# A change to a kernel

A Trainium2 kernel in raw Bass. Each change is traced through the code before it is run; then its result is given, and at the end why.

## The inputs

From the reference program:

~~~python
kernel_name = 'mk_adaln_d1_jaxref_r2_35e9e3'
~~~

The reference program's inputs, by name, type and shape:

~~~text
L0_attn_x: float32 [4, 2048, 512]
L0_attn_Wq: float32 [512, 512]
L0_attn_bq: float32 [512]
L0_attn_Wk: float32 [512, 512]
L0_attn_bk: float32 [512]
L0_attn_Wv: float32 [512, 512]
L0_attn_bv: float32 [512]
L0_attn_Wo: float32 [512, 512]
L0_attn_bo: float32 [512]
L0_ffn_weight: float32 [512, 512]
L0_ffn_bias: float32 [512]
L0_c: float32 [4, 512]
L0_wmod: float32 [512, 3072]
~~~

## The kernel

This version passes the check below. Parts that the changes do not touch are left out, as marked.

~~~python
from contextlib import ExitStack
import concourse.bass as bass
from concourse import mybir
def adaln_block(nc, x, wq, wk, wv, wo, wffn, wmod, c_t, bq_t, bk_t, bv_t, bo, bffn, out):
    f32 = mybir.dt.float32
    f32r = mybir.dt.float32r
    fp8 = mybir.dt.float8e4
    ALU = mybir.AluOpType
    ACT = mybir.ActivationFunctionType
    AX = mybir.AxisListType.X
    P = 128
    NB, S, D = x.shape
    KB = D // P
    TT = 4
    CT = TT * P
    CB = S // CT
    NCH = NB * CB
    BLK = 32
    NBLK = D // BLK
    LN_EPS = 1e-5
    ATT_EPS = 1e-6
    AMAX_TO_S64 = 64.0 / 7.5
    S64_MIN = 64.0 * 1e-30
    X_CAP = 2.0 ** 60
    LN_EXP_SET = "natural_log_exp_and_others"
    GELU_SET = "gelu_apprx_tanh_and_others"
    K_, V_, Q_ = range(3)
# ... lines 28 to 35 left out
    rows_dram = nc.dram_tensor("mod_rows", (NB, 5, D), f32, kind="Internal").ap()
    ctx = ExitStack()
    with ctx:
        def sb(name, shape, dt=f32):
            return ctx.enter_context(nc.sbuf_tensor(name, shape, dt))
        def sem(name):
            return ctx.enter_context(nc.semaphore(name))
# ... lines 43 to 98 left out
        qkv_ps = [ctx.enter_context(nc.psum_tensor(f"qkv_ps{i}", [P, CT], f32)) for i in range(3)]
        ta_ps = [ctx.enter_context(nc.psum_tensor(f"ta_ps{i}", [P, CT], f32)) for i in range(2)]
        tx_ps = ctx.enter_context(nc.psum_tensor("tx_ps", [P, CT], f32))
        o_ps = [ctx.enter_context(nc.psum_tensor(f"o_ps{i}", [P, D], f32)) for i in range(2)]
        WD_BANKS = [tx_ps, *o_ps, tx_ps]
        OUT_BANKS = [*qkv_ps, ta_ps[0]]
        SAW_BANKS = [*o_ps, tx_ps]
        SAW_ROOM = (h2[:, 0], h2[:, 1], ysc)
        MOD_ROWS = (GA, GB, SB, CB1)
        MOD_ROOM = ((2, q_ring[:, 1]), (5, q_ring[:, 2]), (3, ltb), (4, q_ring[:, 1]))
# ... lines 109 to 139 left out
        START = 1
        r1_ok, ulo_ok, o_done, x2_ok, xt_done, xlo_ok, f_done, y_ok, fin_ok = from_start = [
            sem(s) for s in ("r1_ok", "ulo_ok", "o_done", "x2_ok", "xt_done", "xlo_ok", "f_done", "y_ok", "fin_ok")]
        block = ctx.enter_context(nc.Block())
        slot = lambda j: j & 1
        flat = "p k t -> p (k t)"
        passed = {e: sem(f"passed_{name}") for name, e in
                  (("sp", nc.sync), ("pool", nc.gpsimd), ("dve", nc.vector), ("act", nc.scalar))}
        def wait_apart(eng, s, value):
            eng.wait_ge(s, value)
            eng.sem_inc(passed[eng], 1)
        @block.sync
        def _(sp):
            def load_xa(j):
                wait_apart(sp, t_done, KB * (j + 1))
                sp.dma_start(xa[:, :, :], x_v[(j + 1) & (NCH - 1)]).then_inc(xa_ld, 16)
            def load_xb(i, t):
                sp.wait_ge(x2_ok, START + (TT * i + t - 1 if t >= 2 else TT * i))
                sp.dma_start(xb[:, t % 2, :], x_v[i][:, t, :]).then_inc(xb_ld[t % 2], 16)
            def store(i, t, gs):
                sp.wait_ge(fin_ok, START + TT * i + t + 1)
                sp.dma_start(out_v[i][:, t, :], xg[:, gs, t, :]).then_inc(out_st[t], 16)
            def load_rows(n):
                sp.wait_ge(fin_ok, START + TT * CB * n)
                sp.dma_start(rows[:, :, :], rows_dram[bass.ds(n, 1), :, :].rearrange("a r d -> a (r d)").to_broadcast([P, 5 * D])
                             ).then_inc(rows_ld, 16)
# ... lines 166 to 176 left out
            def load_wmod(m):
                grp, room = MOD_ROOM[m]
                sp.dma_start(room[:, :, :], wmod_v[grp]).then_inc(wmod_ld[grp], 16)
# ... lines 180 to 223 left out
        def _(pe):
            def product(psum, parts, start=True, stop=True):
                for m, (a, b) in enumerate(parts):
                    last = pe.matmul(psum, a, b, start=start and m == 0, stop=stop and m == len(parts) - 1)
                return last
            def split3(a_hi, a_lo, b_hi, b_lo):
                return [(a_hi, b_hi), (a_lo, b_hi), (a_hi, b_lo)]
            def transpose_a(j, kb):
                if kb == 0:
                    pe.wait_ge(xn_ok, TT * (j + 1))
                if not (isinstance(j, int) and j == 0 and kb < 2):
                    pe.wait_ge(hlo_ok, KB * j + kb - 1)
                for t in range(TT):
                    last = pe.transpose(ta_ps[kb % 2][:, t * P:(t + 1) * P], xa[:, t, kb * P:(kb + 1) * P], ident[:, :])
                last.then_inc(t_done, 1)
            def qkv(j, fb, which, hs=0):
                if not (isinstance(j, int) and j == 0 and fb == 0):
                    pe.wait_ge((k_ok, v_ok, q_ok)[which], KB * j + fb)
                f = slice(fb * P, (fb + 1) * P)
                for kb in range(KB):
                    if fb == 0 and which == K_:
                        pe.wait_ge(hhi_ok, KB * j + kb + 1)
                        pe.wait_ge(hlo_ok, KB * j + kb + 1)
                    last = product(qkv_ps[which][:, :], split3(w_hi[:, which, kb, f], w_lo[:, which, kb, f],
                                                               hu_hi[:, hs, kb, :], hu_lo[:, hs, kb, :]),
                                   start=kb == 0, stop=kb == KB - 1)
                last.then_inc(mm_done, 1)
            def attn_out(i, t, banks):
                if t == 0:
                    pe.wait_ge(uhi_ok, KB * (i + 1))
                    pe.wait_ge(ulo_ok, START + KB * (i + 1))
                k = slice(t * P, (t + 1) * P)
                product(banks[t][:, :],
                        [p for kb in range(KB) for p in split3(u_hi[:, kb, k], u_lo[:, kb, k],
                                                               wo_hi[:, kb, :], wo_lo[:, kb, :])]
                        + [(sel[:, :], bo_rows[:, :])]).then_inc(o_done, 1)
            def transpose_x(i, t):
                pe.wait_ge(xd_ok, TT * i + t + 1)
                pe.wait_ge(xlo_ok, START + TT * i + t)
                for kb in range(KB):
                    last = pe.transpose(tx_ps[:, kb * P:(kb + 1) * P], h2[:, t % 2, kb * P:(kb + 1) * P], ident[:, :])
                last.then_inc(xt_done, 1)
            def ffn(i, t):
                pe.wait_ge(xhi_ok, TT * i + t + 1)
                pe.wait_ge(xlo_ok, START + TT * i + t + 1)
                product(o_ps[t % 2][:, :],
                        [p for kb in range(KB) for p in split3(xd_hi[:, t % 2, kb, :], xd_lo[:, t % 2, kb, :],
                                                               wd_hi[:, kb, :], wd_lo[:, kb, :])]).then_inc(f_done, 1)
            def mod_row(psum, wm):
                for kb in range(KB):
                    last = pe.matmul(psum[0:NB, :], st[:, kb, :], wm[:, kb, :], start=kb == 0, stop=kb == KB - 1)
                return last
            def row_to_columns(m):
                for ob in range(KB):
                    col = (m * KB + ob) * NB
                    last = pe.transpose(tx_ps[:, col:col + NB], h2[0:NB, m, ob * P:(ob + 1) * P], ident[0:NB, 0:NB])
                last.then_inc(col_ok, 1)
            def late_row(m):
                grp, room = MOD_ROOM[m]
                pe.wait_ge(wmod_ld[grp], 16)
                if m >= 2:
                    pe.wait_ge(row_cp, m - 1)
                mod_row(o_ps[m % 2], room).then_inc(row_ok, 1)
# ... lines 287 to 323 left out
                            last = pe.transpose(ta_ps[0][:, col:col + 2 * NB],
                                                SAW_ROOM[which][0:2 * NB, ob * P:(ob + 1) * P],
                                                ident[0:2 * NB, 0:2 * NB])
                    last.then_inc(bias_ok, 1)
                late_row(fb)
                if fb == KB - 2:
                    pe.wait_ge(bias_cp, 6)
                    transpose_a(1, 0)
                    transpose_a(1, 1)
            pe.wait_ge(wd_q, 5 * TT)
            pe.wait_ge(row_cp, KB)
            for kb in range(KB):
                if kb == 3:
                    pe.wait_ge(wd_lo_ok, 1)
                for t in range(TT):
                    last = pe.transpose(WD_BANKS[kb][:, t * P:(t + 1) * P], g[:, t, kb * P:(kb + 1) * P], ident[:, :])
                last.then_inc(wd_t, 1)
            with nc.tensor.Fori(1, CB) as j:
                for fb in range(KB):
                    for which in (K_, V_, Q_):
                        if fb == KB - 1 and which == Q_:
                            transpose_a(j + 1, 2)
                            transpose_a(j + 1, 3)
                        qkv(j, fb, which, slot(j))
                    if fb == KB - 2:
                        transpose_a(j + 1, 0)
                        transpose_a(j + 1, 1)
            pe.wait_ge(wd_lo_ok, KB)
            pe.wait_ge(wo_hi_ok, 1)
            pe.wait_ge(wo_lo_ok, 1)
            pe.wait_ge(bo_lo_ok, 1)
            pe.wait_ge(sel_ok, 3)
            with nc.tensor.Fori(1, NB) as n:
                with nc.tensor.Fori(0, CB) as c:
                    j = n * CB + c
                    i = j - CB
                    def attn(t):
                        if t < 2:
                            pe.wait_ge(y_ok, START + (TT * i + t - 1 if t else TT * i))
                        else:
                            pe.wait_ge(gelu_ok, TT * i + t - 1)
                        attn_out(i, t, o_ps * 2)
                    def ffn_(t):
                        if t < 2:
                            pe.wait_ge(gelu_ok, TT * i + t + 3)
                        else:
                            pe.wait_ge(y_ok, START + TT * i + t - 1)
                        ffn(i, t)
                    for fb in range(2):
                        for which in (K_, V_, Q_):
                            qkv(j, fb, which)
                    for t in range(TT):
                        attn(t)
                    qkv(j, 2, K_)
                    qkv(j, 2, V_)
                    transpose_x(i, 0)
                    qkv(j, 2, Q_)
                    ffn_(0)
                    transpose_x(i, 1)
                    qkv(j, 3, K_)
                    ffn_(1)
                    transpose_x(i, 2)
                    qkv(j, 3, V_)
                    transpose_x(i, 3)
                    transpose_a(j + 1, 0)
                    transpose_a(j + 1, 1)
                    qkv(j, 3, Q_)
                    ffn_(2)
                    transpose_a(j + 1, 2)
                    transpose_a(j + 1, 3)
                    ffn_(3)
            pe.wait_ge(k_ok, KB * NCH)
            pe.wait_ge(v_ok, KB * NCH)
            pe.wait_ge(q_ok, KB * NCH)
            pe.wait_ge(hlo_ok, KB * (NCH + 1))
            def out(i, t):
                if not (isinstance(i, int) and i == NCH - CB):
                    pe.wait_ge(gelu_ok, TT * (i - 1) + t + 1)
                attn_out(i, t, OUT_BANKS)
            def back(i, t):
                pe.wait_ge(y_ok, START + (TT * i + t - 1))
                ffn(i, t)
            for t in range(TT):
                out(NCH - CB, t)
            transpose_x(NCH - CB, 0)
            with nc.tensor.Fori(NCH - CB, NCH - 1) as i:
                back(i, 0)
                transpose_x(i, 1)
                back(i, 1)
                transpose_x(i, 2)
                back(i, 2)
                out(i + 1, 0)
                transpose_x(i, 3)
                out(i + 1, 1)
                back(i, 3)
                out(i + 1, 2)
                out(i + 1, 3)
                transpose_x(i + 1, 0)
            back(NCH - 1, 0)
            for t in range(1, TT):
                transpose_x(NCH - 1, t)
                back(NCH - 1, t)
        @block.scalar
        def _(act):
            def h_high(j, kb, hs=0, free=None):
                act.wait_ge(t_done, KB * j + kb + 1)
                if kb == 0:
                    if free is not None:
                        act.wait_ge(mm_done, free)
                    act.wait_ge(ca_ok, j + 1)
                nc.scalar.activation(hu_hi[:, hs, kb, :], ta_ps[kb % 2][:, :], ACT.Identity,
                                     scale=ca_cur[:, kb:kb + 1]).then_inc(hhi_ok, 1)
            def exp_of(j, fb, which):
                e, bias, used, done = ((ek, BK, v_ok, ek_e) if which == K_ else (eq, BQ, q_ok, eq_e))
                act.wait_ge(mm_done, 3 * (KB * j + fb) + (1 if which == K_ else 3))
                if isinstance(j, int) and j == 0 and fb == 0:
                    act.wait_ge(bcur_ok, 1)
                else:
                    act.wait_ge(used, KB * j + fb)
                nc.scalar.activation(e[:, :], qkv_ps[which][:, :], ACT.Exp,
                                     bias=b_cur[:, bias, fb:fb + 1]).then_inc(done, 1)
                act.wait_ge(done, 3 * (KB * j + fb) + 1)
                nc.scalar.activation(e[:, :], e[:, :], ACT.Relu, bias=1.0, scale=-1.0).then_inc(done, 1)
                act.wait_ge(done, 3 * (KB * j + fb) + 2)
                nc.scalar.activation(e[:, :], e[:, :], ACT.Identity, bias=1.0, scale=-1.0).then_inc(done, 1)
            def log_x(i, c, fb):
                act.wait_ge(x_ok, KB * i + fb + 1)
                act.wait_ge(r1_ok, START + (KB * i + fb - 1 if fb else KB * i))
                nc.scalar.activation(lt[:, fb % 2, :], q_ring[:, c, fb, :], ACT.Ln, bias=1.0).then_inc(ln_ok, 1)
            def first_recip(i, fb):
                act.wait_ge(ln_ok, KB * i + fb + 1)
                nc.scalar.activation(lt[:, fb % 2, :], lt[:, fb % 2, :], ACT.Exp, scale=-1.0).then_inc(r0_ok, 1)
            def u_high(i, fb, n, u=None):
                u = tb[:, fb % 2, :] if u is None else u
                if fb == 0:
                    act.wait_ge(o_done, START + TT * i)
                    act.wait_ge(kv_s, 6 * (n + 1))
                wait_apart(act, u_ok, KB * i + fb + 1)
                nc.scalar.activation(u_hi[:, fb, :], u, ACT.Identity,
                                     scale=na[:, fb:fb + 1]).then_inc(uhi_ok, 1)
            def gelu(i, t, gs, bank, stored):
                act.wait_ge(o_done, START + TT * i + t + 1)
                act.wait_ge(out_st[t], 16 * (START + stored))
                nc.scalar.activation(xg[:, gs, t, :], bank[:, :], ACT.Gelu_apprx_tanh).then_inc(gelu_ok, 1)
            def xd_high(i, t):
                act.wait_ge(xt_done, START + TT * i + t + 1)
                act.wait_ge(f_done, START + (TT * i + t - 1 if t else TT * i))
                nc.scalar.activation(xd_hi[:, t % 2, :, :].rearrange(flat), tx_ps[:, :],
                                     ACT.Identity).then_inc(xhi_ok, 1)
            def a_only(j):
                first = isinstance(j, int)
                for fb in range(KB):
                    exp_of(j, fb, K_)
                    if fb == KB - 1:
                        h_high(j + 1, 2, slot(j + 1))
                        h_high(j + 1, 3, slot(j + 1))
                    exp_of(j, fb, Q_)
                    if fb == KB - 2:
                        h_high(j + 1, 0, slot(j + 1), None if first else 3 * KB * j)
                        h_high(j + 1, 1, slot(j + 1))
            nc.scalar.preload_act_table_set(LN_EXP_SET)
            act.wait_ge(c_ld, 16)
            nc.scalar.activation(sg[:, 0, :, :], ct[:, :, :], ACT.Exp, scale=-1.0).then_inc(silu_e, 1)
            def w_high(i):
                act.wait_ge(w_ld[i], 16)
                nc.scalar.activation(w_hi[:, i, :, :], q_ring[:, i, :, :], ACT.Identity).then_inc(w_hi_ok, 1)
            w_high(0)
            for kb in range(KB):
                h_high(0, kb)
            w_high(1)
            w_high(2)
            act.wait_ge(bo_ld, 16)
            nc.scalar.activation(bo_rows[:, :], xb[0:64, 1, :], ACT.Identity).then_inc(bo_hi_ok, 1)
            a_only(0)
            for kb in range(KB):
                act.wait_ge(wd_t, kb + 1)
                nc.scalar.activation(wd_hi[:, kb, :], WD_BANKS[kb][:, :], ACT.Identity).then_inc(wd_hi_ok, 1)
            act.wait_ge(wo_ld, 16)
            nc.scalar.activation(wo_hi[:, :, :], q_ring[:, 3, :, :], ACT.Identity).then_inc(wo_hi_ok, 1)
            with nc.scalar.Fori(1, CB) as j:
                a_only(j)
            with nc.scalar.Fori(1, NB) as n:
                act.wait_ge(bcur_ok, n + 1)
                with nc.scalar.Fori(0, CB) as c:
                    j = n * CB + c
                    i = j - CB
                    log_x(i, c, 0)
                    log_x(i, c, 1)
                    first_recip(i, 0)
                    first_recip(i, 1)
                    exp_of(j, 0, K_)
                    log_x(i, c, 2)
                    first_recip(i, 2)
                    u_high(i, 0, n - 1)
                    log_x(i, c, 3)
                    first_recip(i, 3)
                    u_high(i, 1, n - 1)
                    exp_of(j, 0, Q_)
                    u_high(i, 2, n - 1)
                    exp_of(j, 1, K_)
                    u_high(i, 3, n - 1)
                    exp_of(j, 1, Q_)
                    nc.scalar.preload_act_table_set(GELU_SET)
                    for t in range(TT):
                        gelu(i, t, 1, o_ps[t % 2], i)
                    nc.scalar.preload_act_table_set(LN_EXP_SET)
                    exp_of(j, 2, K_)
                    xd_high(i, 0)
                    exp_of(j, 2, Q_)
                    xd_high(i, 1)
                    exp_of(j, 3, K_)
                    xd_high(i, 2)
                    xd_high(i, 3)
                    h_high(j + 1, 0, 0, 3 * KB * (j + 1))
                    h_high(j + 1, 1)
                    exp_of(j, 3, Q_)
                    h_high(j + 1, 2)
                    h_high(j + 1, 3)
            def gelu_(i, t):
                gelu(i, t, slot(i), OUT_BANKS[t], i - 1)
            def u_high_(i, c, fb):
                u_high(i, fb, NB - 1, q_ring[:, c, fb, :])
            i = NCH - CB
            log_x(i, 0, 0)
            first_recip(i, 0)
            log_x(i, 0, 1)
            first_recip(i, 1)
            log_x(i, 0, 2)
            first_recip(i, 2)
            u_high_(i, 0, 0)
            log_x(i, 0, 3)
            first_recip(i, 3)
            u_high_(i, 0, 1)
            u_high_(i, 0, 2)
            u_high_(i, 0, 3)
            nc.scalar.preload_act_table_set(GELU_SET)
            act.wait_ge(t_done, KB * (NCH + 1))
            for t in range(TT):
                gelu_(i, t)
            nc.scalar.preload_act_table_set(LN_EXP_SET)
            with nc.scalar.Fori(0, CB - 1) as c:
                i = c + (NCH - CB)
                log_x(i + 1, c + 1, 0)
                log_x(i + 1, c + 1, 1)
                first_recip(i + 1, 0)
                first_recip(i + 1, 1)
                xd_high(i, 0)
                log_x(i + 1, c + 1, 2)
                first_recip(i + 1, 2)
                xd_high(i, 1)
                u_high_(i + 1, c + 1, 0)
                log_x(i + 1, c + 1, 3)
                first_recip(i + 1, 3)
                u_high_(i + 1, c + 1, 1)
                u_high_(i + 1, c + 1, 2)
                xd_high(i, 2)
                u_high_(i + 1, c + 1, 3)
                nc.scalar.preload_act_table_set(GELU_SET)
                gelu_(i + 1, 0)
                xd_high(i, 3)
                gelu_(i + 1, 1)
                gelu_(i + 1, 2)
                gelu_(i + 1, 3)
                nc.scalar.preload_act_table_set(LN_EXP_SET)
            for t in range(TT):
                xd_high(NCH - 1, t)
        @block.gpsimd
        def _(pool):
            def rstd_a(j):
                wait_apart(pool, sta_ok, 5 * (j + 1))
                nc.gpsimd.tensor_scalar(vea[:, :], mva[:, :, 1], LN_EPS, None, ALU.add).then_inc(rsa_ok, 1)
                pool.wait_ge(rsa_ok, 2 * j + 1)
                nc.gpsimd.tensor_tensor(rsa[:, :], vea[:, :], mhalf[:, :], ALU.pow).then_inc(rsa_ok, 1)
            def u_of(i, c, fb, u=None):
                u = tb[:, fb % 2, :] if u is None else u
                wait_apart(pool, r1_ok, START + KB * i + fb + 1)
                nc.gpsimd.tensor_tensor(u, q_ring[:, c, fb, :], tb[:, fb % 2, :],
                                        ALU.mult).then_inc(u_ok, 1)
            def gate(i, t, n, gs):
                if t == 0:
                    pool.wait_ge(rows_ld, 16 * (n + 1))
                wait_apart(pool, gelu_ok, TT * i + t + 1)
                nc.gpsimd.tensor_tensor(xg[:, gs, t, :], xg[:, gs, t, :], rows[:, GA, :], ALU.mult).then_inc(gg_ok, 1)
            def rstd_b(i, t):
                s = TT * i + t
                wait_apart(pool, stb_ok, 2 * s + 2)
                nc.gpsimd.tensor_scalar(veb[:, t:t + 1], mvb[:, t, 1:2], LN_EPS, None, ALU.add).then_inc(rsb_ok, 1)
                pool.wait_ge(rsb_ok, 2 * s + 1)
                nc.gpsimd.tensor_tensor(rsb[:, t:t + 1], veb[:, t:t + 1], mhalf[:, 0:1], ALU.pow).then_inc(rsb_ok, 1)
            def dequant(i, t):
                s = TT * i + t
                wait_apart(pool, qn, 6 * s + 6)
                nc.gpsimd.tensor_tensor(h2[:, t % 2, :].rearrange("p (b e) -> p b e", e=BLK),
                                        y8[:, t % 2, :].rearrange("p (b e) -> p b e", e=BLK),
                                        s64[:, t, :].unsqueeze(2).to_broadcast([P, NBLK, BLK]),
                                        ALU.mult).then_inc(xd_ok, 1)
            def add_bias(i, t, gs):
                wait_apart(pool, qn, 6 * (TT * i + t) + 6)
                nc.gpsimd.tensor_tensor(xg[:, gs, t, :], xg[:, gs, t, :], rows[:, GBB, :], ALU.add).then_inc(x2b_ok, 1)
            def final(i, t, gs):
                s = TT * i + t
                pool.wait_ge(y_ok, START + s + 1)
                wait_apart(pool, x2b_ok, s + 1)
                nc.gpsimd.tensor_tensor(xg[:, gs, t, :], xg[:, gs, t, :], ysc[:, :], ALU.add).then_inc(fin_ok, 1)
            nc.gpsimd.memset(ident[:, :], 0.0).then_inc(ident_ok, 1)
            nc.gpsimd.memset(mhalf[:, :], -0.5).then_inc(mhalf_ok, 1)
            pool.wait_ge(ident_ok, 1)
            nc.gpsimd.affine_select(out=ident[:, :], in_=ident[:, :], compare_op=ALU.not_equal, fill=1.0, base=0,
                                    pattern=[[-1, P]], channel_multiplier=1).then_inc(ident_ok, 1)
            for s in from_start:
                pool.sem_inc(s, START)
            for s in out_st:
                pool.sem_inc(s, 16 * START)
            pool.wait_ge(mhalf_ok, 1)
            rstd_a(0)
            rstd_a(1)
            with nc.gpsimd.Fori(1, CB) as j:
                rstd_a(j + 1)
            with nc.gpsimd.Fori(1, NB) as n:
                with nc.gpsimd.Fori(0, CB) as c:
                    j = n * CB + c
                    i = j - CB
                    for fb in range(KB):
                        u_of(i, c, fb)
                    gate(i, 0, n - 1, 1)
                    rstd_a(j + 1)
                    gate(i, 1, n - 1, 1)
                    rstd_b(i, 0)
                    gate(i, 2, n - 1, 1)
                    rstd_b(i, 1)
                    gate(i, 3, n - 1, 1)
                    dequant(i, 0)
                    rstd_b(i, 2)
                    add_bias(i, 0, 1)
                    dequant(i, 1)
                    rstd_b(i, 3)
                    add_bias(i, 1, 1)
                    dequant(i, 2)
                    final(i, 0, 1)
                    add_bias(i, 2, 1)
                    dequant(i, 3)
                    final(i, 1, 1)
                    add_bias(i, 3, 1)
                    final(i, 2, 1)
                    final(i, 3, 1)
            def u_of_(i, c, fb):
                u_of(i, c, fb, q_ring[:, c, fb, :])
            def gate_(i, t):
                gate(i, t, NB - 1, slot(i))
            i = NCH - CB
            for fb in range(KB):
                u_of_(i, 0, fb)
            gate_(i, 0)
            gate_(i, 1)
            rstd_b(i, 0)
            gate_(i, 2)
            rstd_b(i, 1)
            gate_(i, 3)
            dequant(i, 0)
            with nc.gpsimd.Fori(0, CB - 1) as c:
                i = c + (NCH - CB)
                gs = slot(i)
                add_bias(i, 0, gs)
                dequant(i, 1)
                rstd_b(i, 2)
                u_of_(i + 1, c + 1, 0)
                final(i, 0, gs)
                add_bias(i, 1, gs)
                u_of_(i + 1, c + 1, 1)
                rstd_b(i, 3)
                dequant(i, 2)
                u_of_(i + 1, c + 1, 2)
                final(i, 1, gs)
                u_of_(i + 1, c + 1, 3)
                add_bias(i, 2, gs)
                dequant(i, 3)
                final(i, 2, gs)
                gate_(i + 1, 0)
                add_bias(i, 3, gs)
                rstd_b(i + 1, 0)
                gate_(i + 1, 1)
                rstd_b(i + 1, 1)
                final(i, 3, gs)
                dequant(i + 1, 0)
                gate_(i + 1, 2)
                gate_(i + 1, 3)
            i, gs = NCH - 1, slot(NCH - 1)
            add_bias(i, 0, gs)
            dequant(i, 1)
            rstd_b(i, 2)
            add_bias(i, 1, gs)
            final(i, 0, gs)
            rstd_b(i, 3)
            dequant(i, 2)
            add_bias(i, 2, gs)
            final(i, 1, gs)
            dequant(i, 3)
            add_bias(i, 3, gs)
            final(i, 2, gs)
            final(i, 3, gs)
        @block.vector
        def _(dve):
            def stats_a(j):
                dve.wait_ge(xa_ld, 16 * (j + 1))
                for t in range(TT):
                    last = nc.vector.bn_stats(st6a[:, t, :], xa[:, t, :])
                last.then_inc(sta_ok, 1)
                wait_apart(dve, sta_ok, 5 * j + 1)
                for t in range(TT):
                    nc.vector.bn_aggr(mva[:, t, :], st6a[:, t, :]).then_inc(sta_ok, 1)
            def norm_a(j):
                dve.wait_ge(rsa_ok, 2 * (j + 1))
                dve.wait_ge(sta_ok, 5 * (j + 1))
                for t in range(TT):
                    nc.vector.tensor_scalar(xa[:, t, :], xa[:, t, :], mva[:, t, 0:1], rsa[:, t:t + 1],
                                            ALU.subtract, ALU.mult).then_inc(xn_ok, 1)
            def ca_now(j):
                if not (isinstance(j, int) and j == 0):
                    dve.wait_ge(hlo_ok, KB * j)
                nc.vector.tensor_copy(ca_cur[:, :], ca1[:, j & (NCH - 1), :]).then_inc(ca_ok, 1)
            def h_low(j, kb, hs=0):
                dve.wait_ge(hhi_ok, KB * j + kb + 1)
                nc.vector.scalar_tensor_tensor(out=hu_lo[:, hs, kb, :], in0=ta_ps[kb % 2][:, :], scalar=ca_cur[:, kb:kb + 1],
                                               in1=hu_hi[:, hs, kb, :].bitcast(f32), op0=ALU.mult,
                                               op1=ALU.subtract).then_inc(hlo_ok, 1)
            def k_of(j, fb, c):
                dve.wait_ge(ek_e, 3 * (KB * j + fb) + 3)
                nc.vector.scalar_tensor_tensor(out=ek[:, :], in0=qkv_ps[K_][:, :], scalar=b_cur[:, BK1, fb:fb + 1],
                                               in1=ek[:, :], op0=ALU.add, op1=ALU.max,
                                               accum_out=k_acc[:, fb, bass.ds(c, 1)]).then_inc(k_ok, 1)
            def v_of(j, fb, c):
                dve.wait_ge(mm_done, 3 * (KB * j + fb) + 2)
                dve.wait_ge(k_ok, KB * j + fb + 1)
                nc.vector.scalar_tensor_tensor(out=ek[:, :], in0=qkv_ps[V_][:, :], scalar=b_cur[:, BV, fb:fb + 1],
                                               in1=ek[:, :], op0=ALU.add, op1=ALU.mult,
                                               accum_out=kv_acc[:, fb, bass.ds(c, 1)]).then_inc(v_ok, 1)
            def q_of(j, fb, c, i=None):
                dve.wait_ge(eq_e, 3 * (KB * j + fb) + 3)
                if i is not None:
                    dve.wait_ge(u_ok, KB * i + fb + 1)
                nc.vector.scalar_tensor_tensor(out=q_ring[:, c, fb, :], in0=qkv_ps[Q_][:, :],
                                               scalar=b_cur[:, BQ1, fb:fb + 1], in1=eq[:, :],
                                               op0=ALU.add, op1=ALU.max).then_inc(q_ok, 1)
            def batch_sums(n):
                b = 6 * n
                dve.wait_ge(k_ok, KB * CB * (n + 1))
                dve.wait_ge(v_ok, KB * CB * (n + 1))
                nc.vector.tensor_reduce(ks[:, :], k_acc[:, :, :], AX, ALU.add).then_inc(kv_s, 1)
                nc.vector.tensor_reduce(kv[:, :], kv_acc[:, :, :], AX, ALU.add).then_inc(kv_s, 1)
                dve.wait_ge(kv_s, b + 2)
                nc.vector.tensor_scalar(kse[:, :], ks[:, :], 1.0 / ATT_EPS, None, ALU.mult).then_inc(kv_s, 1)
                nc.vector.tensor_scalar(kmx[:, :], ks[:, :], 1e-37, None, ALU.max).then_inc(kv_s, 1)
                dve.wait_ge(kv_s, b + 4)
                nc.vector.reciprocal(rk[:, :], kmx[:, :]).then_inc(kv_s, 1)
                dve.wait_ge(kv_s, b + 5)
                nc.vector.scalar_tensor_tensor(out=na[:, :], in0=kv[:, :], scalar=-1.0, in1=rk[:, :],
                                               op0=ALU.mult, op1=ALU.mult).then_inc(kv_s, 1)
            def x_of(i, c, fb):
                dve.wait_ge(q_ok, KB * i + fb + 1)
                nc.vector.tensor_scalar(q_ring[:, c, fb, :], q_ring[:, c, fb, :], kse[:, fb:fb + 1], X_CAP,
                                        ALU.mult, ALU.min).then_inc(x_ok, 1)
            def newton_a(i, c, fb, freed):
                dve.wait_ge(r0_ok, KB * i + fb + 1)
                dve.wait_ge(*freed)
                nc.vector.scalar_tensor_tensor(out=tb[:, fb % 2, :], in0=q_ring[:, c, fb, :], scalar=1.0,
                                               in1=lt[:, fb % 2, :], op0=ALU.add, op1=ALU.mult).then_inc(t_ok, 1)
            def newton_b(i, fb):
                dve.wait_ge(t_ok, KB * i + fb + 1)
                nc.vector.scalar_tensor_tensor(out=tb[:, fb % 2, :], in0=tb[:, fb % 2, :], scalar=2.0,
                                               in1=lt[:, fb % 2, :], op0=ALU.subtract, op1=ALU.mult).then_inc(r1_ok, 1)
            def newton(i, c, fb):
                s = KB * i + fb
                newton_a(i, c, fb, (ulo_ok, START + (s - 1 if fb else s)))
                newton_b(i, fb)
            def u_low(i, fb, u=None):
                u = tb[:, fb % 2, :] if u is None else u
                dve.wait_ge(uhi_ok, KB * i + fb + 1)
                nc.vector.scalar_tensor_tensor(out=u_lo[:, fb, :], in0=u, scalar=na[:, fb:fb + 1],
                                               in1=u_hi[:, fb, :].bitcast(f32), op0=ALU.mult,
                                               op1=ALU.subtract).then_inc(ulo_ok, 1)
            def x2_add(i, t, gs=1):
                dve.wait_ge(gg_ok, TT * i + t + 1)
                dve.wait_ge(xb_ld[t % 2], 32 * i + 16 * (t // 2 + 1))
                nc.vector.tensor_tensor(xg[:, gs, t, :], xg[:, gs, t, :], xb[:, t % 2, :], ALU.add).then_inc(x2_ok, 1)
            def x2_stats(i, t, gs=1):
                wait_apart(dve, x2_ok, START + TT * i + t + 1)
                nc.vector.bn_stats(st6b[:, t, :], xg[:, gs, t, :]).then_inc(stb_ok, 1)
            def x2_aggr(i, t):
                wait_apart(dve, stb_ok, 2 * (TT * i + t) + 1)
                nc.vector.bn_aggr(mvb[:, t, :], st6b[:, t, :]).then_inc(stb_ok, 1)
            def h_blocks(t):
                return h2[:, t % 2, :].rearrange("p (b e) -> p b e", e=BLK)
            def q_centre(i, t, gs=1):
                s = TT * i + t
                dve.wait_ge(stb_ok, 2 * s + 2)
                dve.wait_ge(xt_done, START + (s - 1 if t else s))
                nc.vector.scalar_tensor_tensor(out=h2[:, t % 2, :], in0=xg[:, gs, t, :], scalar=mvb[:, t, 0:1],
                                               in1=rows[:, CB1, :], op0=ALU.subtract, op1=ALU.mult).then_inc(qn, 1)
            def q_adaln(i, t):
                s = TT * i + t
                dve.wait_ge(rsb_ok, 2 * s + 2)
                dve.wait_ge(qn, 6 * s + 1)
                nc.vector.scalar_tensor_tensor(out=h2[:, t % 2, :], in0=h2[:, t % 2, :], scalar=rsb[:, t:t + 1],
                                               in1=rows[:, SB, :], op0=ALU.mult, op1=ALU.add).then_inc(qn, 1)
            def q_amax(i, t):
                dve.wait_ge(qn, 6 * (TT * i + t) + 2)
                nc.vector.tensor_reduce(amax[:, t, :], h_blocks(t), AX, ALU.max,
                                        apply_absolute_value=True).then_inc(qn, 1)
            def q_scale(i, t):
                dve.wait_ge(qn, 6 * (TT * i + t) + 3)
                nc.vector.tensor_scalar(s64[:, t, :], amax[:, t, :], AMAX_TO_S64, S64_MIN, ALU.mult,
                                        ALU.max).then_inc(qn, 1)
            def q_recip(i, t):
                dve.wait_ge(qn, 6 * (TT * i + t) + 4)
                nc.vector.reciprocal(r64[:, t, :], s64[:, t, :]).then_inc(qn, 1)
            def q_grid(i, t):
                wait_apart(dve, qn, 6 * (TT * i + t) + 5)
                nc.vector.tensor_tensor(y8[:, t % 2, :].rearrange("p (b e) -> p b e", e=BLK), h_blocks(t),
                                        r64[:, t, :].unsqueeze(2).to_broadcast([P, NBLK, BLK]), ALU.mult,
                                        saturate=False).then_inc(qn, 1)
            def xd_low(i, t):
                dve.wait_ge(xhi_ok, TT * i + t + 1)
                nc.vector.tensor_tensor(xd_lo[:, t % 2, :, :].rearrange(flat), tx_ps[:, :],
                                        xd_hi[:, t % 2, :, :].rearrange(flat).bitcast(f32),
                                        ALU.subtract).then_inc(xlo_ok, 1)
            def y_of(i, t):
                dve.wait_ge(f_done, START + TT * i + t + 1)
                dve.wait_ge(fin_ok, START + TT * i + t)
                nc.vector.tensor_tensor(ysc[:, :], o_ps[t % 2][:, :], rows[:, GB, :], ALU.mult).then_inc(y_ok, 1)
            def biases(n):
                if not (isinstance(n, int) and n == 0):
                    dve.wait_ge(q_ok, KB * CB * n)
                nc.vector.tensor_copy(b_cur[:, :, :], b_all[:, n, :, :]).then_inc(bcur_ok, 1)
                dve.wait_ge(bcur_ok, n + 1)
# ... lines 858 to 861 left out
            dve.wait_ge(silu_e, 1)
            nc.vector.tensor_scalar(sg[:, 1, :, :], sg[:, 0, :, :], 1.0, None, ALU.add).then_inc(silu_v, 1)
            dve.wait_ge(silu_v, 1)
            nc.vector.reciprocal(sg[:, 0, :, :], sg[:, 1, :, :]).then_inc(silu_v, 1)
# ... lines 866 to 869 left out
            def w_low(i):
                dve.wait_ge(w_hi_ok, i + 1)
                nc.vector.tensor_tensor(w_lo[:, i, :, :], q_ring[:, i, :, :], w_hi[:, i, :, :].bitcast(f32),
                                        ALU.subtract).then_inc(w_lo_ok, 1)
# ... lines 874 to 877 left out
            for r in range(CB):
                nc.vector.tensor_scalar(ca1[:, :, :].rearrange("p (n r) k -> p r n k", r=CB)[:, r, :, :],
                                        tx_ps[:, 0:KB * NB].rearrange("p (k n) -> p n k", n=NB), 1.0, None,
                                        ALU.add).then_inc(ca1_ok, 1)
            dve.wait_ge(ca1_ok, CB)
# ... lines 883 to 910 left out
            for src, dst in ((BK, BK1), (BQ, BQ1)):
                nc.vector.tensor_scalar(b_all[:, :, dst, :], b_all[:, :, src, :], 1.0, None,
                                        ALU.add).then_inc(bias_cp, 1)
            dve.wait_ge(bias_cp, 8)
# ... lines 915 to 930 left out
            def row_in(m):
                r = MOD_ROWS[m]
                dve.wait_ge(row_ok, m + 1)
                nc.vector.tensor_scalar(rows[0:NB, r, :], o_ps[m % 2][0:NB, :], 1.0 if r == CB1 else 0.0, None,
                                        ALU.add).then_inc(row_cp, 1)
            def away_from_zero(r, m):
                dve.wait_ge(row_cp, m + 1)
                nc.vector.tensor_scalar(h2[0:NB, 0, :], rows[0:NB, r, :], 0.0, 2.0, ALU.is_ge, ALU.mult).then_inc(row_st, 1)
                nc.vector.scalar_tensor_tensor(out=h2[0:NB, 1, :], in0=rows[0:NB, r, :], scalar=-1.0,
                                               in1=rows[0:NB, r, :], op0=ALU.mult, op1=ALU.max).then_inc(row_st, 1)
                dve.wait_ge(row_st, 4 * m + 2)
                nc.vector.tensor_scalar(h2[0:NB, 1, :], h2[0:NB, 1, :], 0.25, None, ALU.max).then_inc(row_st, 1)
                dve.wait_ge(row_st, 4 * m + 3)
                nc.vector.scalar_tensor_tensor(out=rows[0:NB, r, :], in0=h2[0:NB, 0, :], scalar=1.0,
                                               in1=h2[0:NB, 1, :], op0=ALU.subtract, op1=ALU.mult).then_inc(row_st, 1)
            def a_only(j, c, between=lambda fb: None):
                for fb in range(KB):
                    k_of(j, fb, c)
# ... lines 949 to 962 left out
            def weights_between(fb):
                if fb == 0:
                    dve.wait_ge(bo_hi_ok, 1)
                    nc.vector.tensor_tensor(bo_rows[32:64, :], xb[32:64, 1, :], bo_rows[32:64, :].bitcast(f32),
                                            ALU.subtract).then_inc(bo_lo_ok, 1)
                    dve.wait_ge(wffn_ld, 16)
                row_in(fb)
                if fb in (1, 2):
                    away_from_zero((GA, GB)[fb - 1], fb - 1)
                ffn_weight(fb)
# ... lines 973 to 985 left out
            with nc.vector.Fori(1, NB) as n:
# ... lines 987 to 989 left out
                with nc.vector.Fori(0, CB) as c:
# ... lines 991 to 1010 left out
                    dve.wait_ge(rows_ld, 16 * n)
                    x2_add(i, 0)
                    x2_stats(i, 0)
                    x2_aggr(i, 0)
                    norm_a(j + 1)
                    x2_add(i, 1)
                    q_centre(i, 0)
                    x2_stats(i, 1)
                    q_adaln(i, 0)
                    x2_aggr(i, 1)
                    q_amax(i, 0)
                    q_scale(i, 0)
                    q_recip(i, 0)
                    x2_add(i, 2)
                    q_grid(i, 0)
                    x2_stats(i, 2)
                    q_centre(i, 1)
                    x2_aggr(i, 2)
                    q_adaln(i, 1)
                    x2_add(i, 3)
                    q_amax(i, 1)
                    x2_stats(i, 3)
                    q_scale(i, 1)
                    k_of(j, 2, c)
                    q_recip(i, 1)
                    xd_low(i, 0)
                    q_grid(i, 1)
                    v_of(j, 2, c)
                    x2_aggr(i, 3)
                    q_centre(i, 2)
                    q_adaln(i, 2)
                    q_amax(i, 2)
                    q_of(j, 2, c, i)
                    q_scale(i, 2)
                    xd_low(i, 1)
                    q_recip(i, 2)
                    q_grid(i, 2)
                    q_centre(i, 3)
                    y_of(i, 0)
                    q_adaln(i, 3)
                    q_amax(i, 3)
                    q_scale(i, 3)
                    q_recip(i, 3)
                    q_grid(i, 3)
                    k_of(j, 3, c)
                    xd_low(i, 2)
                    y_of(i, 1)
                    v_of(j, 3, c)
                    xd_low(i, 3)
                    h_low(j + 1, 0)
                    h_low(j + 1, 1)
                    y_of(i, 2)
                    q_of(j, 3, c, i)
                    h_low(j + 1, 2)
                    h_low(j + 1, 3)
                    y_of(i, 3)
            batch_sums(NB - 1)
            dve.wait_ge(kv_s, 6 * NB)
            def newton_(m, c, fb):
                newton_a(m, c, fb, (u_ok, KB * m + (fb - 1 if fb else 0)))
                newton_b(m, fb)
            def u_low_(m, c, fb):
                u_low(m, fb, q_ring[:, c, fb, :])
            def first_tiles(m, behind):
                gs = slot(m)
                x2_add(m, 0, gs)
                x2_stats(m, 0, gs)
                x2_aggr(m, 0)
                behind(0)
                q_centre(m, 0, gs)
                x2_add(m, 1, gs)
                q_adaln(m, 0)
                x2_stats(m, 1, gs)
                q_amax(m, 0)
                x2_aggr(m, 1)
                q_scale(m, 0)
                q_recip(m, 0)
                behind(1)
                q_grid(m, 0)
            i = NCH - CB
            x_of(i, 0, 0)
            x_of(i, 0, 1)
            x_of(i, 0, 2)
            x_of(i, 0, 3)
            newton_(i, 0, 0)
            newton_(i, 0, 1)
            newton_(i, 0, 2)
            u_low_(i, 0, 0)
            newton_(i, 0, 3)
            u_low_(i, 0, 1)
            u_low_(i, 0, 2)
            u_low_(i, 0, 3)
            dve.wait_ge(rows_ld, 16 * NB)
            first_tiles(i, lambda step: None)
            with nc.vector.Fori(0, CB - 1) as c:
                i = c + (NCH - CB)
                m, cm, gs = i + 1, c + 1, slot(i)
                x_of(m, cm, 0)
                x_of(m, cm, 1)
                xd_low(i, 0)
                x2_add(i, 2, gs)
                q_centre(i, 1, gs)
                x2_stats(i, 2, gs)
                q_adaln(i, 1)
                x2_aggr(i, 2)
                q_amax(i, 1)
                x_of(m, cm, 2)
                q_scale(i, 1)
                x_of(m, cm, 3)
                q_recip(i, 1)
                newton_(m, cm, 0)
                q_grid(i, 1)
                y_of(i, 0)
                q_centre(i, 2, gs)
                x2_add(i, 3, gs)
                newton_(m, cm, 1)
                q_adaln(i, 2)
                x2_stats(i, 3, gs)
                q_amax(i, 2)
                xd_low(i, 1)
                q_scale(i, 2)
                x2_aggr(i, 3)
                q_recip(i, 2)
                newton_(m, cm, 2)
                q_grid(i, 2)
                u_low_(m, cm, 0)
                newton_(m, cm, 3)
                y_of(i, 1)
                u_low_(m, cm, 1)
                q_centre(i, 3, gs)
                u_low_(m, cm, 2)
                xd_low(i, 2)
                q_adaln(i, 3)
                u_low_(m, cm, 3)
                q_amax(i, 3)
                y_of(i, 2)
                q_scale(i, 3)
                q_recip(i, 3)
                q_grid(i, 3)
                first_tiles(m, lambda step: xd_low(i, 3) if step == 0 else y_of(i, 3))
            i, gs = NCH - 1, slot(NCH - 1)
            xd_low(i, 0)
            x2_add(i, 2, gs)
            q_centre(i, 1, gs)
            x2_stats(i, 2, gs)
            q_adaln(i, 1)
            x2_aggr(i, 2)
            q_amax(i, 1)
            q_scale(i, 1)
            q_recip(i, 1)
            x2_add(i, 3, gs)
            q_grid(i, 1)
            x2_stats(i, 3, gs)
            q_centre(i, 2, gs)
            x2_aggr(i, 3)
            q_adaln(i, 2)
            y_of(i, 0)
            q_amax(i, 2)
            xd_low(i, 1)
            q_scale(i, 2)
            q_recip(i, 2)
            q_grid(i, 2)
            q_centre(i, 3, gs)
            q_adaln(i, 3)
            q_amax(i, 3)
            q_scale(i, 3)
            xd_low(i, 2)
            q_recip(i, 3)
            q_grid(i, 3)
            y_of(i, 1)
            y_of(i, 2)
            xd_low(i, 3)
            y_of(i, 3)
def kernel(L0_attn_x, L0_attn_Wq, L0_attn_bq, L0_attn_Wk, L0_attn_bk, L0_attn_Wv, L0_attn_bv, L0_attn_Wo,
           L0_attn_bo, L0_ffn_weight, L0_ffn_bias, L0_c, L0_wmod):
    import numpy as np
    import concourse.bacc as bacc
    from concourse.bass_utils import run_bass_kernel_spmd
    def columns(v):
        return np.ascontiguousarray(np.moveaxis(np.asarray(v).reshape(*v.shape[:-1], 4, 128), -1, 0).swapaxes(1, -1))
    arrays = {
        "x": L0_attn_x, "wq": L0_attn_Wq, "wk": L0_attn_Wk, "wv": L0_attn_Wv, "wo": L0_attn_Wo,
        "wffn": L0_ffn_weight, "wmod": L0_wmod, "c_t": columns(L0_c), "bq_t": columns(L0_attn_bq),
        "bk_t": columns(L0_attn_bk), "bv_t": columns(L0_attn_bv), "bo": np.asarray(L0_attn_bo).reshape(1, -1),
        "bffn": np.asarray(L0_ffn_bias).reshape(1, -1),
    }
    arrays = {k: np.ascontiguousarray(v) for k, v in arrays.items()}
    nc = bacc.Bacc("TRN2", target_bir_lowering=False, num_devices=1)
    f32 = mybir.dt.float32
    args = [nc.dram_tensor(k, v.shape, f32, kind="ExternalInput").ap() for k, v in arrays.items()]
    out = nc.dram_tensor("out", arrays["x"].shape, f32, kind="ExternalOutput").ap()
    adaln_block(nc, *args, out)
    r = run_bass_kernel_spmd(nc, [arrays], core_ids=[0])
    return r.results[0]["out"]
~~~

## The check

Each version is built for the chip and then run in the instruction-level simulator with its race detector on. The run must end, and the outputs must be finite and agree with the reference within bounds. A version can fail by a data race, a semaphore race, a deadlock, NaN or inf, wrong values, a read of memory that it has not written, or a refusal by the build. The simulator fills memory that was never written with NaN and refuses most reads of bytes that still belong to an earlier tile.

## Change 1, to the kernel above

~~~diff
--- before.py
+++ after.py
@@ -403,9 +403,10 @@
             def back(i, t):
                 pe.wait_ge(y_ok, START + (TT * i + t - 1))
                 ffn(i, t)
-            for t in range(TT):
+            for t in range(TT - 1):
                 out(NCH - CB, t)
             transpose_x(NCH - CB, 0)
+            out(NCH - CB, TT - 1)
             with nc.tensor.Fori(NCH - CB, NCH - 1) as i:
                 back(i, 0)
                 transpose_x(i, 1)
@@ -417,8 +418,8 @@
                 out(i + 1, 1)
                 back(i, 3)
                 out(i + 1, 2)
+                transpose_x(i + 1, 0)
                 out(i + 1, 3)
-                transpose_x(i + 1, 0)
             back(NCH - 1, 0)
             for t in range(1, TT):
                 transpose_x(NCH - 1, t)
@@ -558,8 +559,10 @@
             u_high_(i, 0, 3)
             nc.scalar.preload_act_table_set(GELU_SET)
             act.wait_ge(t_done, KB * (NCH + 1))
-            for t in range(TT):
+            for t in range(TT - 1):
                 gelu_(i, t)
+            xd_high(i, 0)
+            gelu_(i, 3)
             nc.scalar.preload_act_table_set(LN_EXP_SET)
             with nc.scalar.Fori(0, CB - 1) as c:
                 i = c + (NCH - CB)
@@ -567,7 +570,6 @@
                 log_x(i + 1, c + 1, 1)
                 first_recip(i + 1, 0)
                 first_recip(i + 1, 1)
-                xd_high(i, 0)
                 log_x(i + 1, c + 1, 2)
                 first_recip(i + 1, 2)
                 xd_high(i, 1)
@@ -583,9 +585,10 @@
                 xd_high(i, 3)
                 gelu_(i + 1, 1)
                 gelu_(i + 1, 2)
+                xd_high(i + 1, 0)
                 gelu_(i + 1, 3)
                 nc.scalar.preload_act_table_set(LN_EXP_SET)
-            for t in range(TT):
+            for t in range(1, TT):
                 xd_high(NCH - 1, t)
         @block.gpsimd
         def _(pool):
@@ -703,8 +706,8 @@
                 rstd_b(i + 1, 0)
                 gate_(i + 1, 1)
                 rstd_b(i + 1, 1)
+                dequant(i + 1, 0)
                 final(i, 3, gs)
-                dequant(i + 1, 0)
                 gate_(i + 1, 2)
                 gate_(i + 1, 3)
             i, gs = NCH - 1, slot(NCH - 1)
@@ -1120,12 +1123,12 @@
                 q_recip(i, 1)
                 newton_(m, cm, 0)
                 q_grid(i, 1)
-                y_of(i, 0)
+                x2_add(i, 3, gs)
                 q_centre(i, 2, gs)
-                x2_add(i, 3, gs)
                 newton_(m, cm, 1)
                 q_adaln(i, 2)
                 x2_stats(i, 3, gs)
+                y_of(i, 0)
                 q_amax(i, 2)
                 xd_low(i, 1)
                 q_scale(i, 2)
@@ -1135,19 +1138,20 @@
                 q_grid(i, 2)
                 u_low_(m, cm, 0)
                 newton_(m, cm, 3)
-                y_of(i, 1)
                 u_low_(m, cm, 1)
                 q_centre(i, 3, gs)
                 u_low_(m, cm, 2)
                 xd_low(i, 2)
                 q_adaln(i, 3)
+                y_of(i, 1)
+                q_amax(i, 3)
                 u_low_(m, cm, 3)
-                q_amax(i, 3)
-                y_of(i, 2)
                 q_scale(i, 3)
                 q_recip(i, 3)
                 q_grid(i, 3)
-                first_tiles(m, lambda step: xd_low(i, 3) if step == 0 else y_of(i, 3))
+                y_of(i, 2)
+                xd_low(i, 3)
+                first_tiles(m, lambda step: None if step == 0 else y_of(i, 3))
             i, gs = NCH - 1, slot(NCH - 1)
             xd_low(i, 0)
             x2_add(i, 2, gs)
~~~

### Trace

1. The hunks, in order.
 - PE prologue of the tail: the loop over `out(NCH - CB, t)` now covers t = 0..2, then comes `transpose_x(NCH - CB, 0)`, then `out(NCH - CB, TT - 1)`. Touches `OUT_BANKS`, `tx_ps`, `o_done`, `xt_done`.
 - PE tail loop: `transpose_x(i + 1, 0)` moves in front of `out(i + 1, 3)`.
 - ACT prologue: three `gelu_`, then `xd_high(i, 0)`, then `gelu_(i, 3)`. Touches `xhi_ok`, `gelu_ok`.
 - ACT loop top: `xd_high(i, 0)` leaves.
 - ACT loop end: `xd_high(i + 1, 0)` enters before `gelu_(i + 1, 3)`; the closing loop starts at t = 1.
 - Pool loop: `dequant(i + 1, 0)` moves ahead of `final(i, 3, gs)`. Touches `h2`, `xd_ok`, `fin_ok`.
 - DVE loop, first part: `x2_add(i, 3, gs)` moves up, `y_of(i, 0)` moves down.
 - DVE loop, second part: `y_of(i, 1)`, `y_of(i, 2)` and `u_low_(m, cm, 3)` move later; `xd_low(i, 3)` leaves `first_tiles` and runs before it.

2. PE prologue. Put i0 = NCH - CB. The main loop runs i = 0..i0-1, so it issues 4·i0 each of `attn_out`, `gelu`, `dequant` and `transpose_x`. At its end `o_done` is START + 4·i0, `gelu_ok` is 4·i0 and `xd_ok` is 4·i0, provided no unseen line adds to them; the printed waits carry exactly this offset. `out(i0, 0..2)` brings `o_done` to START + 4·i0 + 3. Next in PE program order is `transpose_x(i0, 0)`, which begins with `pe.wait_ge(xd_ok, TT * i + t + 1)`, that is 4·i0 + 1. Only then does PE come to `out(i0, 3)`. Question: can `xd_ok` get there before `out(i0, 3)` has run?

3. The only printed increment of `xd_ok` is in `dequant`. The Pool prologue is not touched by the diff: `gate_(i, 0)`, `gate_(i, 1)`, `rstd_b(i, 0)`, `gate_(i, 2)`, `rstd_b(i, 1)`, `gate_(i, 3)`, `dequant(i, 0)`. So `dequant(i0, 0)` stands behind `gate_(i0, 3)`. That gate does `wait_apart(pool, gelu_ok, TT * i + t + 1)`, that is `gelu_ok` >= 4·i0 + 4. A Pool wait holds back everything after it in that engine's stream, so `xd_ok` stays at 4·i0 until the fourth gelu is done.

4. ACT side. The first three `gelu_` raise `gelu_ok` to 4·i0 + 3. Then `xd_high(i0, 0)` waits `act.wait_ge(xt_done, START + TT * i + t + 1)`, which only `transpose_x(i0, 0)` can meet, and that is blocked on PE. Even without this, `gelu_(i0, 3)` needs `o_done` >= START + 4·i0 + 4, which comes from `out(i0, 3)`, behind the same transpose on PE. The cycle is therefore: PE at `xd_ok`, Pool at `gelu_ok`, ACT at `xt_done`, PE again.

5. Could another increment break the cycle? `pool.sem_inc(s, START)` covers `from_start`, which contains `xt_done` and `o_done`, and the waits carry START for them. `xd_ok` and `gelu_ok` are not in that list, and their waits carry no START. `gelu_ok` is incremented only in `gelu`, once per tile. The three values fall one short each: 4·i0 against 4·i0 + 1, 4·i0 + 3 against 4·i0 + 4, START + 4·i0 against START + 4·i0 + 1 on `xt_done`. The old order ran all four `out` first, so `gate_(i, 3)` could be met; the new order takes that away.

6. PE loop, first trip and on (were it reached): `transpose_x(i + 1, 0)` before `out(i + 1, 3)`. Here Pool issues `dequant(i + 1, 0)` before `gate_(i + 1, 2)` and `gate_(i + 1, 3)`, so the loop copy does not have the cycle. With m = i + 1, `dequant(m, 0)` needs `q_grid(m, 0)`, which follows `y_of(i, 3)` on DVE; that needs `f_done` from `back(i, 3)`, issued before `out(m, 2)`, and `fin_ok` START + 4i + 3 from `final(i, 2)`, earlier on Pool. The loop is sound there, and the mismatch is with the prologue alone.

7. ACT loop. `xd_high(m, 0)` waits `f_done` START + 4m, met by `back(i, 3)`, and `xt_done` START + 4m + 1. `gelu_(m, 2)` precedes it and needs `out(m, 2)`, which PE issues before the transpose. Its Identity runs under the gelu set; the Trainium skill's page on activation LUTs says cheap functions such as copy and identity are in every set. The closing loop from t = 1 fits, since tile 0 of NCH - 1 was done in the last trip.

8. Pool swap. `dequant(m, 0)` writes `h2[:, 0]`; `final(i, 3)` touches `xg` and `ysc`, so the two share no bytes. The earlier reader of `h2[:, 0]`, `transpose_x(i, 2)`, is fenced by `q_centre(m, 0)` waiting `xt_done` START + 4m.

9. DVE moves. `x2_add(i, 3)` waits `xb_ld[1]` at 32i + 32; `load_xb(i, 3)` needs `x2_ok` START + 4i + 2, met by `x2_add(i, 1)`. `y_of(i, 0)` later delays `back(i, 2)`, whose wait is `y_ok` START + 4i + 1; no DVE line between depends on that. `newton_(m, cm, 3)` needs `u_ok` 4m + 2, from `u_of_(m, 1)` behind `final(i, 0)`, whose `y_of(i, 0)` is now before it on DVE. `u_low_(m, cm, 3)` needs `u_of_(m, 3)` behind `final(i, 1)`, and `y_of(i, 1)` comes before it. `u_low_(m, cm, 2)` needs `u_of_(m, 2)`, ahead of `final(i, 1)`. Nothing more turns up.

10. Weighing. The printed lines of PE, ACT and Pool close a cycle at the tail's prologue, on every schedule, since each wait is in a fixed program order and each value is one increment short. DVE and SP cannot supply any of the three. The main loop before it is unchanged, so nothing new is met earlier. The forecast is a hang: PE in `transpose_x(NCH - CB, 0)`, Pool in `gate_(i, 3)`, ACT in `xd_high(i, 0)`.

Verdict before the run: it deadlocks (chance of passing: 2 in 100).

### Result

The version deadlocked.

~~~text
DeadlockException: Deadlock detected!
simulate(): machine quiescent with 6 timeline(s) still parked — deadlock:
  Core 0: ACT waits for PE, PE waits for PL, PL waits for ACT.
  The program has branches, so an instruction said to be still to come may never run.
  Core 0: ACT is stuck at I-2129 (EventSemaphore, just before kernel.py:472): xt_done (Sem185) is 49 and must be >= 50. PE I-1319 (Matmult, kernel.py:264) would add 1, but comes 4 instructions after I-1315, where PE is stuck; 7 more instructions would add to it.
  Core 0: PE is stuck at I-1315 (EventSemaphore, just before kernel.py:264): xd_ok (Sem178) is 48 and must be >= 49. PL I-2582 (TensorTensor, kernel.py:619) would add 1, but comes 3 instructions after I-2578, where PL is stuck; 7 more instructions would add to it.
  Core 0: PL is stuck at I-2578 (EventSemaphore, just before kernel.py:609): gelu_ok (Sem173) is 51 and must be >= 52. ACT I-2133 (Activation, kernel.py:468) would add 1, but comes 3 instructions after I-2129, where ACT is stuck; 4 more instructions would add to it.
  Core 0: SP is stuck at I-4297 (FusedRegOps, just before kernel.py:158): x2_ok (Sem184) is 51 and must be >= 53. DVE I-3904 (TensorTensor, kernel.py:810) would add 1, but comes 5 instructions after I-3895, where DVE is stuck; 5 more instructions would add to it.
  Core 0: DVE is stuck at I-3895 (TensorTensor, kernel.py:849): xhi_ok (Sem180) is 48 and must be >= 49. ACT I-2130 (Activation, kernel.py:472) would add 1, but comes 1 instruction after I-2129, where ACT is stuck; 7 more instructions would add to it.
~~~

## Trying a fix

Steps 2 to 4 of the trace found it: PE wants `xd_ok` 49 and has 48, PL wants `gelu_ok` 52 and has 51, ACT wants `xt_done` 50 and has 49. The Pool prologue must issue `dequant(i, 0)` before `gate_(i, 3)`, matching its loop and keeping the early transpose.

~~~diff
--- before.py
+++ after.py
@@ -682,6 +682,6 @@
             gate_(i, 2)
             rstd_b(i, 1)
+            dequant(i, 0)
             gate_(i, 3)
-            dequant(i, 0)
             with nc.gpsimd.Fori(0, CB - 1) as c:
                 i = c + (NCH - CB)
~~~

`dequant(i, 0)` needs only `q_grid(i, 0)`, and DVE is already past it, parked on `xhi_ok` 49. `xd_ok` then reaches 49, `transpose_x` runs, `xd_high` follows, `out(i, 3)` and the fourth gelu feed `gate_(i, 3)`. No count changes, and `h2` and `xg` share no bytes. The remaining risk is a tail-loop order that the first hang hid, likely only through the unprinted SP order; the printed waits close no cycle there. Chance of passing: 88 in 100.

The patched version passed the check.

The run confirms that the patched order ends with outputs within bounds in the simulator; it was not run on a chip. The patch cures the cycle and keeps each hunk of the change, though no hunk was tested alone. It gives up only the fourth gate's place ahead of `dequant(i, 0)`. That `h2` and `xg` share no bytes rests on left-out allocations, as the order on SP does. Putting the prologue's early `transpose_x` and `xd_high` back would by the printed waits open the cycle too, but would take back part of the change (not run).

## Why change 1 failed

The rule comes from the code: a wait holds back what follows it in its engine's stream, so an instruction that another engine needs must not stand behind a wait that this other engine's later work has to meet, directly or, as here, through a third engine. Before the change the same Pool order was safe, because PE issued all four `out` and ACT all four `gelu_` first. The Trainium skill's page on hangs names unsatisfiable semaphore waits as a cause, so a chip would hang too (not run).

The trace in hindsight. The forecast was right. Step 3 decided it: `dequant(i0, 0)` stands "behind `gate_(i0, 3)`"; steps 4 and 5 closed the cycle. Step 2's proviso, "provided no unseen line adds to them", is settled for `xd_ok` and `gelu_ok` by the message's values, with i0 = 12; the message gives no value of `o_done`. Steps 6 to 9, which found the loop's moves sound, agree with the patched version, which keeps those moves and passed as a whole.

To carry over. When a software-pipelined tail is reordered on several engines, check the prologue's copy of each moved pair on every engine: here the loop's `dequant` already stood ahead of the last two gates, so the moved transpose was safe there, but the prologue's stood behind `gate_(i, 3)`.
